# Ordering of the last tile's softmax statistics on the scalar engine in a hand-synchronised graph-attention layer

A Trainium2 kernel in raw Bass, reviewed for correctness before it was run.

## The reference

~~~python
import numpy as np
import jax
import jax.numpy as jnp
def _softmax(x, axis=-1):
    return jax.nn.softmax(x, axis=axis)
def _gelu(x):
    return jax.nn.gelu(x, approximate=True)
def _silu(x):
    return jax.nn.silu(x)
def _sigmoid(x):
    return jax.nn.sigmoid(x)
def _layernorm(x, axis=-1, eps=1e-5):
    m = jnp.mean(x, axis=axis, keepdims=True)
    v = jnp.var(x, axis=axis, keepdims=True)
    return (x - m) / jnp.sqrt(v + eps)
def _scatter_add(tgt, idx, src, axis=0):
    return tgt.at[idx].add(src)
def _segment_sum(src, seg, n):
    return jax.ops.segment_sum(src, seg, n)
kernel_name = 'mk_adj_resnorm_d1_adj_128_1341cc'
def setup_inputs(seed: int = 0):
    np.random.seed(seed)
    _w = jnp.asarray
    def _rec_inputs():
        import jax
        import jax.numpy as jnp
        _gk = jax.random.key(seed)
        x = -0.000929 + 1 * jax.random.normal(jax.random.fold_in(_gk, 1), (8192, 128), jnp.float32)
        _a = jax.random.bernoulli(jax.random.fold_in(_gk, 2), 0.00390625, (8192, 8192))
        _a = jnp.logical_or(_a, jnp.swapaxes(_a, -1, -2))
        _a = jnp.logical_or(_a, jnp.eye(8192, dtype=bool))
        adj = _a.astype(jnp.int32)
        return x, adj
    x, adj = _rec_inputs()
    def _L0_gnn_setup():
        import jax, jax.numpy as jnp
        import numpy as np
        N = 8192
        IN = 128
        OUT = 128
        THR = 0.0001
        ALPHA = 0.2
        NEG = -1000000000.0
        key = jax.random.key(seed)
        k1, k2, k3, k4 = jax.random.split(key, 4)
        inp = jax.random.normal(k1, (N, IN), jnp.float32)
        W = jax.random.normal(k2, (IN, OUT), jnp.float32) * (1.414 * np.sqrt(2.0 / (IN + OUT)))
        a = jax.random.normal(k3, (2 * OUT, 1), jnp.float32) * (1.414 * np.sqrt(2.0 / (2 * OUT + 1)))
        adj = jax.random.randint(k4, (N, N), 0, 2, jnp.int32)
        return {'input': inp, 'W': W, 'a': a, 'adj': adj, 'M': N}
    _L0_gnn_all = _L0_gnn_setup()
    _L0_gnn_in = {k: v for k, v in _L0_gnn_all.items() if k in ('W', 'a', )}
    del _L0_gnn_all
    return {
        "x": x,
        "adj": adj,
        "L0_gnn_W": _L0_gnn_in["W"],
        "L0_gnn_a": _L0_gnn_in["a"],
    }
def reference(x, adj, L0_gnn_W, L0_gnn_a):
    import jax
    import jax.numpy as jnp
    def _L0_gnn_ref(input, W, a, adj, M):
        import jax, jax.numpy as jnp
        import numpy as np
        N = 8192
        IN = 128
        OUT = 128
        THR = 0.0001
        ALPHA = 0.2
        NEG = -1000000000.0
        h = input @ W
        a_src = a[:OUT, 0]
        a_dst = a[OUT:, 0]
        e = jax.nn.leaky_relu((h[:M] @ a_src)[:, None] + (h @ a_dst)[None, :], negative_slope=ALPHA)
        valid = (adj[:M] > 0) & (h.sum(axis=1) != 0)[None, :]
        att = jax.nn.softmax(jnp.where(valid, e, NEG), axis=1)
        att = jnp.where(valid, att, 0.0)
        L = valid.sum(axis=1).astype(h.dtype)
        top = att.max(axis=1)
        attention = jnp.where(att >= THR, att, 0.0) * L[:, None]
        attention = jnp.where((top > THR)[:, None], attention, 0.0)
        h_prime = attention @ h
        return jax.nn.elu(h[:M] + h_prime)
    x = _layernorm(x + _L0_gnn_ref(x, L0_gnn_W, L0_gnn_a, adj, 8192), axis=-1)
    return x
_drawn_inputs = setup_inputs
def setup_inputs(seed=0):
    import zlib
    import numpy as np
    out = dict(_drawn_inputs(seed))
    spreads = {}
    factors = {}
    for name, (base, spread) in spreads.items():
        noise = np.random.default_rng([zlib.crc32(name.encode()), seed]).standard_normal(out[name].shape)
        drawn = base * np.exp(spread * noise) if base else spread * noise
        out[name] = jnp.asarray(drawn.astype(out[name].dtype))
    for name, factor in factors.items():
        out[name] = (out[name] * factor).astype(out[name].dtype)
    return out
~~~

## The kernel before

This version failed with a data race:

~~~text
RaceCondition: Single-core race (core 0)
WRITE(stats) without proper synchronization with prior op READ(stats) which is Pool instruction #491, but this WRITE is only synchronized with Pool instructions through #490.
Prior Instruction I-380 :  PL TensorScalarPtr out=[dt.float32@gate_set+4:[[6, 128], [1, 1]]] in=[dt.float32@gate_set+3:[[6, 128], [1, 1]], 0.0001, dt.float32@stats_set+5:[[6, 128], [1, 1]]] op0=AluOpType.is_gt reverse0=False op1=AluOpType.mult reverse1=False apply_transpose=False is_tensor_scalar_addr=False is_scalar_tensor_tensor=False is_tensor_tensor_scan=False negate_second_output=False  update:S[gate_link]++1
Current Instruction I-998 : ACT Activation out=[dt.float32@addends_set+20:[[24, 128], [1, 4]], dt.float32@stats_set+5:[[6, 128], [1, 1]]] in=[dt.float32@n_inv_set+4:[[8, 128], [1, 4]], dt.float32@consts_set+3:[[4, 128], [1, 1]], -1, 0] func=ActivationFunctionType.Identity  update:S[stats_ready]++1
~~~

~~~python
import concourse.bass as bass
from concourse import mybir
from contextlib import ExitStack
def graph_attention_layer(nc, x, adj, W, a, q_dram, out):
    fp32, u8, i32 = mybir.dt.float32, mybir.dt.uint8, mybir.dt.int32
    ALU = mybir.AluOpType
    ACT = mybir.ActivationFunctionType
    AX = mybir.AxisListType
    N, F = x.shape
    P = 128
    F3 = F + 3
    NT = N // P
    CH = 2048
    NCH = N // CH
    TC = 4096
    NTC = N // TC
    GB = 8
    GC = GB * P
    NG = N // GC
    GPC = CH // GC
    GPT = TC // GC
    NTR = 2
    AHEAD = 3
    NPT = 4
    XB = 4
    XC = XB * P
    NX = NT // XB
    NXB = 4
    ALPHA, THR, EPS = 0.2, 1e-4, 1e-5
    BIG = float(2 ** 60)
    x_tiles = x.rearrange("(t p) f -> t p f", p=P)
    x_steps = x.rearrange("(s t p) f -> s p t f", t=XB, p=P)
    q_flat = q_dram.rearrange("t p -> (t p)")
    adj_tiles = adj.rearrange("(t p) n -> t p n", p=P)
    out_tiles = out.rearrange("(t p) f -> t p f", p=P)
    ctx = ExitStack()
    with ctx:
        def sb(name, shape, dt=fp32):
            return ctx.enter_context(nc.sbuf_tensor(name, shape, dt))
        def sem(name):
            return ctx.enter_context(nc.semaphore(name))
        ident = sb("ident", [P, P])
        ones = sb("ones", [1, P])
        W_sb = sb("W_sb", [P, F3])
        WT_sb = sb("WT_sb", [P, P])
        a3 = sb("a3", [P, 3])
        h_sb = sb("h_sb", [P, NT, F3])
        s_col, d_col, sum_col = (h_sb[:, :, F + i:F + i + 1].rearrange("p t a -> p (t a)")
                                 for i in range(3))
        q_row = sb("q_row", [P, N])
        adj_sb = sb("adj_sb", [P, NCH, CH], i32)
        w_sb = sb("w_sb", [P, 2, CH])
        p_sb = sb("p_sb", [P, 2, N])
        pT = sb("pT", [P, NPT, GC])
        xT = pT[:, 0, :].rearrange("p (s c) -> p s c", s=2)
        x_in = p_sb[:, 1, 0:NXB * XC].rearrange("p (s t f) -> p s t f", s=NXB, t=XB)
        n_inv = sb("n_inv", [P, 2, NCH])
        d_max = sb("d_max", [P, 2])
        K_sb = sb("K_sb", [P, 2])
        q_col = sb("q_col", [P, NT])
        qT_sb = sb("qT_sb", [NT, P])
        r_bias = sb("r_bias", [P, NT])
        max_c = sb("max_c", [P, 2, NCH])
        row_max = sb("row_max", [P, 2])
        shift = sb("shift", [P, 2])
        sum_c = sb("sum_c", [P, 2, NCH])
        stats = sb("stats", [P, 2, 3])
        addends = sb("addends", [P, 2, 3, NCH])
        gate = sb("gate", [P, 2, 3])
        hp_sb = sb("hp_sb", [P, 2, F])
        g_sb = sb("g_sb", [P, 2, F])
        neg = sb("neg", [P, 2, F])
        e_neg = sb("e_neg", [P, 2, F])
        x_res = sb("x_res", [P, 2, F])
        y_sb = sb("y_sb", [P, 2, F])
        elu = sb("elu", [P, 2, 2, F])
        spread = sb("spread", [P, 2, 2, F])
        consts = sb("consts", [P, 4])
        rs = sb("rs", [P, 2, 10])
        o_sb = sb("o_sb", [P, 2, F])
        tr_ps = [ctx.enter_context(nc.psum_tensor(f"tr_ps{i}", [P, GC], fp32)) for i in range(NTR)]
        acc_ps = [ctx.enter_context(nc.psum_tensor(f"acc_ps{i}", [P, 512], fp32)) for i in range(2)]
        h_ps = [ctx.enter_context(nc.psum_tensor(f"h_ps{i}", [P, 512], fp32)) for i in range(2)]
        xT_ps = [tr_ps[i][:, 0:512] for i in range(2)]
        hs_ps = [[h_ps[i][:, 0:2 * F3], tr_ps[i][:, 512:512 + 2 * F3]] for i in range(2)]
        k_ps = acc_ps[1]
        w_ps = acc_ps[0]
        passed = sem("passed")
        consts_zeroed = sem("consts_zeroed")
        consts_ready = sem("consts_ready")
        weights_loaded = sem("weights_loaded")
        WT_done = sem("WT_done")
        WT_copied = sem("WT_copied")
        Wa_done = sem("Wa_done")
        Wa_copied = sem("Wa_copied")
        x_loaded = [sem(f"x_loaded{i}") for i in range(NXB)]
        xT_done = sem("xT_done")
        xT_copied = sem("xT_copied")
        first_mm = sem("first_mm")
        h_copied = sem("h_copied")
        adj_loaded = [sem(f"adj_loaded{c}") for c in range(NCH)]
        adj_used = sem("adj_used")
        inv_ready = sem("inv_ready")
        masked_ready = sem("masked_ready")
        rowmax_ready = sem("rowmax_ready")
        dmax_done = sem("dmax_done")
        dmaxT_done = sem("dmaxT_done")
        dtop_done = sem("dtop_done")
        dtop_spread = sem("dtop_spread")
        K_ready = sem("K_ready")
        q_link = sem("q_link")
        qT_done = sem("qT_done")
        qT_copied = sem("qT_copied")
        q_stored = sem("q_stored")
        q_loaded = [sem(f"q_loaded{c}") for c in range(NCH)]
        bias_ready = sem("bias_ready")
        shift_ready = sem("shift_ready")
        relu_done = sem("relu_done")
        exp_done = sem("exp_done")
        stats_ready = sem("stats_ready")
        gate_link = sem("gate_link")
        gate_ready = sem("gate_ready")
        thr_done = sem("thr_done")
        tr_done = sem("tr_done")
        evac_done = sem("evac_done")
        mm_done = sem("mm_done")
        g_ready = sem("g_ready")
        hp_ready = sem("hp_ready")
        neg_ready = sem("neg_ready")
        recip_ready = sem("recip_ready")
        eneg_ready = sem("eneg_ready")
        xres_loaded = [sem(f"xres_loaded{i}") for i in range(2)]
        y_link = sem("y_link")
        y_ready = sem("y_ready")
        root_link = sem("root_link")
        rs_ready = sem("rs_ready")
        out_ready = sem("out_ready")
        out_stored = [sem(f"out_stored{i}") for i in range(2)]
        block = ctx.enter_context(nc.Block())
        def wait_apart(eng, *waits):
            for semaphore, value in waits:
                eng.wait_ge(semaphore, value)
            eng.sem_inc(passed, 1)
        def slots(eng, slot, last_lag, ahead=0, head=4):
            def straight(k):
                slot(k, k % 2, lambda lag: 0 <= k - lag < NT)
            for k in range(head):
                straight(k)
            with eng.Fori(head // 2, NT // 2 - ahead) as i:
                for u in range(2):
                    slot(i * 2 + u, u, lambda lag: True)
            for k in range(NT - 2 * ahead, NT + last_lag):
                straight(k)
        @block.sync
        def _(sp):
            sp.dma_start(W_sb[:, 0:F], W).then_inc(weights_loaded, 16)
            sp.dma_start(a3[:, 0:1], a[0:F, :]).then_inc(weights_loaded, 16)
            sp.dma_start(a3[:, 1:2], a[F:2 * F, :]).then_inc(weights_loaded, 16)
            for s in range(NXB):
                sp.dma_start(x_in[:, s, :, :], x_steps[s]).then_inc(x_loaded[s], 16)
            with sp.Fori(1, NX // NXB) as i:
                for b in range(NXB):
                    sp.wait_ge(xT_done, i * NXB + (b + 1 - NXB))
                    sp.dma_start(x_in[:, b, :, :], x_steps[bass.ds(i * NXB + b, 1)]
                                 .rearrange("s p t f -> p (s t) f")).then_inc(x_loaded[b], 16)
            for c in range(NCH):
                sp.dma_start(adj_sb[:, c, :], adj_tiles[0, :, c * CH:(c + 1) * CH])\
                  .then_inc(adj_loaded[c], 16)
            sp.wait_ge(qT_copied, 1)
            sp.dma_start(q_dram, qT_sb[:, :]).then_inc(q_stored, 16)
            sp.wait_ge(q_stored, 16)
            for c in range(NCH):
                sp.dma_start(q_row[:, c * CH:(c + 1) * CH],
                             q_flat[c * CH:(c + 1) * CH].partition_broadcast(P))\
                  .then_inc(q_loaded[c], 16)
            def slot(k, u, live):
                v = 1 - u
                for c in range(NCH):
                    if live(0) and not (isinstance(k, int) and k == 0):
                        sp.wait_ge(adj_used, k * NCH + (c + 1 - NCH))
                        sp.dma_start(adj_sb[:, c, :],
                                     adj_tiles[bass.ds(k, 1), :, c * CH:(c + 1) * CH]
                                     .rearrange("t p n -> (t p) n"))\
                          .then_inc(adj_loaded[c], 16)
                    if c == 0 and live(3):
                        if not isinstance(k, int) or k >= 5:
                            sp.wait_ge(y_ready, k - 4)
                        sp.dma_start(x_res[:, v, :], x_tiles[bass.ds(k - 3, 1)]
                                     .rearrange("t p f -> (t p) f")).then_inc(xres_loaded[v], 16)
                    if c == 1 and live(6):
                        sp.wait_ge(out_ready, k - 5)
                        sp.dma_start(out_tiles[bass.ds(k - 6, 1)].rearrange("t p f -> (t p) f"),
                                     o_sb[:, u, :]).then_inc(out_stored[u], 16)
            slots(sp, slot, 6, head=6)
            for u in range(2):
                sp.wait_ge(out_stored[u], 16 * (NT // 2))
        @block.gpsimd
        def _(pool):
            nc.gpsimd.memset(ident[:, :], 0.0).then_inc(consts_zeroed, 1)
            nc.gpsimd.memset(ones[:, :], 1.0).then_inc(consts_ready, 1)
            nc.gpsimd.memset(a3[:, 2:3], 1.0).then_inc(consts_ready, 1)
            for i, value in enumerate((EPS, -EPS / 2, 1.5, float(CH))):
                nc.gpsimd.memset(consts[:, i:i + 1], value).then_inc(consts_ready, 1)
            pool.wait_ge(consts_zeroed, 1)
            nc.gpsimd.affine_select(out=ident[:, :], in_=ident[:, :], compare_op=ALU.not_equal,
                                    fill=1.0, base=0, pattern=[[-1, P]], channel_multiplier=1)\
              .then_inc(consts_ready, 1)
            def slot(k, u, live):
                v = 1 - u
                if live(1):
                    wait_apart(pool, (recip_ready, k))
                    nc.gpsimd.tensor_scalar(gate[:, v, 1:2], gate[:, v, 0:1], THR, stats[:, v, 2:3],
                                            ALU.is_gt, ALU.mult).then_inc(gate_link, 1)
                    pool.wait_ge(gate_link, k)
                    nc.gpsimd.tensor_tensor(gate[:, v, 2:3], gate[:, v, 1:2], gate[:, v, 0:1],
                                            ALU.mult).then_inc(gate_ready, 1)
                if live(2):
                    pool.wait_ge(hp_ready, k - 1)
                    nc.gpsimd.tensor_tensor(g_sb[:, u, :], hp_sb[:, u, :],
                                            h_sb[:, bass.ds(k - 2, 1), 0:F].rearrange("p a f -> p (a f)"),
                                            ALU.add).then_inc(g_ready, 1)
                    wait_apart(pool, (g_ready, k - 1))
                    nc.gpsimd.tensor_scalar(neg[:, u, :], g_sb[:, u, :], 0.0, 0.0, ALU.min, ALU.add)\
                      .then_inc(neg_ready, 1)
                if live(3):
                    j = k - 3
                    nc.gpsimd.tensor_scalar(elu[:, v, 0, :], g_sb[:, v, :], 0.0, -1.0, ALU.max, ALU.add)\
                      .then_inc(y_link, 1)
                    pool.wait_ge(y_link, j * 2 + 1)
                    pool.wait_ge(eneg_ready, k - 2)
                    nc.gpsimd.tensor_tensor(elu[:, v, 1, :], elu[:, v, 0, :], e_neg[:, v, :], ALU.add)\
                      .then_inc(y_link, 1)
                    pool.wait_ge(y_link, j * 2 + 2)
                    if isinstance(k, int):
                        pool.wait_ge(xres_loaded[v], 16 * (j // 2 + 1))
                    else:
                        pool.wait_ge(xres_loaded[v], (j + (1 if u == 0 else 2)) * 8)
                    nc.gpsimd.tensor_tensor(y_sb[:, v, :], elu[:, v, 1, :], x_res[:, v, :], ALU.add)\
                      .then_inc(y_ready, 1)
                if live(4):
                    j = k - 4
                    if not isinstance(k, int):
                        wait_apart(pool, (rs_ready, k - 3), (out_stored[u], (j - u) * 8))
                    else:
                        pool.wait_ge(rs_ready, k - 3)
                        if j >= 2:
                            pool.wait_ge(out_stored[u], 16 * (j // 2))
                    nc.gpsimd.tensor_scalar(o_sb[:, u, :], y_sb[:, u, :], rs[:, u, 1:2], rs[:, u, 9:10],
                                            ALU.add, ALU.mult).then_inc(out_ready, 1)
            slots(pool, slot, 4, head=6)
        @block.scalar
        def _(act):
            nc.scalar.preload_act_table_set("natural_log_exp_and_others")
            act.wait_ge(consts_ready, 7)
            act.wait_ge(WT_done, 1)
            nc.scalar.copy(WT_sb[:, :], w_ps[:, 0:P]).then_inc(WT_copied, 1)
            act.wait_ge(Wa_done, 1)
            nc.scalar.copy(W_sb[:, F:F3], w_ps[:, 128:131]).then_inc(Wa_copied, 1)
            def first(s, u, peeled):
                act.wait_ge(xT_done, s + 1)
                if not peeled:
                    act.wait_ge(first_mm, s - 1)
                nc.scalar.copy(xT[:, u, :], xT_ps[u]).then_inc(xT_copied, 1)
            for s in range(2):
                first(s, s, True)
            with act.Fori(1, NX // 2) as i:
                for u in range(2):
                    first(i * 2 + u, u, False)
            def relu(k, u, c):
                nc.scalar.activation(p_sb[:, u, c * CH:(c + 1) * CH], q_row[:, c * CH:(c + 1) * CH],
                                     ACT.Relu, bias=r_bias[:, bass.ds(k, 1)],
                                     scale=-(1 - ALPHA) / ALPHA).then_inc(relu_done, 1)
            act.wait_ge(bias_ready, 1)
            for c in range(NCH):
                act.wait_ge(q_loaded[c], 16)
                relu(0, 0, c)
            def exp(k, u, c):
                pc = p_sb[:, u, c * CH:(c + 1) * CH]
                nc.scalar.activation(pc, pc, ACT.Exp, bias=shift[:, u:u + 1],
                                     accum_out=sum_c[:, u, c:c + 1]).then_inc(exp_done, 1)
            def evac(k, g):
                n = k * NG + g
                act.wait_ge(tr_done, n + 1)
                if not isinstance(n, int) or n >= NPT:
                    act.wait_ge(mm_done, n + (1 - NPT))
                nc.scalar.copy(pT[:, g % NPT, :], tr_ps[g % NTR][:, :]).then_inc(evac_done, 1)
            def root(u, to, values, function=ACT.Identity, **kw):
                nc.scalar.activation(rs[:, u, to:to + 1], values, function, **kw).then_inc(root_link, 1)
            def stat(u, to, values, **kw):
                nc.scalar.activation(addends[:, u, to, :], values, ACT.Identity,
                                     accum_out=stats[:, u, to:to + 1], **kw).then_inc(stats_ready, 1)
            def sums(k, u):
                act.wait_ge(exp_done, (k + 1) * NCH)
                stat(u, 0, sum_c[:, u, :])
                stat(u, 1, sum_c[:, u, :], scale=THR)
                stat(u, 2, n_inv[:, u, :], scale=-1.0, bias=consts[:, 3:4])
            def slot(k, u, live):
                v = 1 - u
                if live(0):
                    act.wait_ge(rowmax_ready, k + 1)
                    nc.scalar.mul(shift[:, u:u + 1], row_max[:, u:u + 1], -1.0).then_inc(shift_ready, 1)
                    act.wait_ge(shift_ready, k + 1)
                    exp(k, u, 0)
                last = isinstance(k, int) and k == NT - 1
                if last:
                    for c in range(1, NCH):
                        exp(k, u, c)
                    sums(k, u)
                if live(3):
                    act.wait_ge(neg_ready, k - 2)
                    nc.scalar.activation(e_neg[:, v, :], neg[:, v, :], ACT.Exp).then_inc(eneg_ready, 1)
                for c in range(NCH):
                    if live(0) and c + 1 < NCH and not last:
                        exp(k, u, c + 1)
                    if live(1):
                        for g in range(c * GPC, (c + 1) * GPC):
                            evac(k - 1, g)
                    if live(-1):
                        relu(k + 1, v, c)
                    if c == 0 and live(2):
                        act.wait_ge(mm_done, (k - 1) * NG)
                        act.wait_ge(gate_ready, k - 1)
                        nc.scalar.activation(hp_sb[:, u, :], acc_ps[u][:, 0:F], ACT.Identity,
                                             scale=gate[:, u, 2:3]).then_inc(hp_ready, 1)
                    if c == 1 and live(4):
                        act.wait_ge(y_ready, k - 3)
                        nc.scalar.activation(spread[:, u, 0, :], y_sb[:, u, :], ACT.Identity,
                                             accum_out=rs[:, u, 0:1]).then_inc(root_link, 1)
                        act.wait_ge(root_link, (k - 4) * 9 + 1)
                        root(u, 1, rs[:, u, 0:1], scale=-1.0 / F)
                    if c == 2 and live(4):
                        act.wait_ge(root_link, (k - 4) * 9 + 2)
                        nc.scalar.activation(spread[:, u, 1, :], y_sb[:, u, :], ACT.Square,
                                             bias=rs[:, u, 1:2], accum_out=rs[:, u, 2:3])\
                          .then_inc(root_link, 1)
                    if c == 3 and live(4):
                        act.wait_ge(root_link, (k - 4) * 9 + 3)
                        root(u, 3, rs[:, u, 2:3], scale=1.0 / F, bias=consts[:, 0:1])
                        root(u, 4, rs[:, u, 2:3], scale=-0.5 / F, bias=consts[:, 1:2])
                        act.wait_ge(root_link, (k - 4) * 9 + 4)
                        root(u, 5, rs[:, u, 3:4], ACT.Ln)
                if live(4):
                    act.wait_ge(root_link, (k - 4) * 9 + 6)
                    root(u, 6, rs[:, u, 5:6], ACT.Exp, scale=-0.5)
                if live(0) and not last:
                    sums(k, u)
                if live(4):
                    act.wait_ge(root_link, (k - 4) * 9 + 7)
                    root(u, 7, rs[:, u, 6:7], scale=rs[:, u, 6:7])
                    act.wait_ge(root_link, (k - 4) * 9 + 8)
                    root(u, 8, rs[:, u, 7:8], scale=rs[:, u, 4:5], bias=consts[:, 2:3])
                    act.wait_ge(root_link, (k - 3) * 9)
                    nc.scalar.activation(rs[:, u, 9:10], rs[:, u, 8:9], ACT.Identity,
                                         scale=rs[:, u, 6:7]).then_inc(rs_ready, 1)
            slots(act, slot, 4, ahead=1)
        @block.vector
        def _(dve):
            def first(s, u):
                dve.wait_ge(first_mm, s + 1)
                for half in range(2):
                    nc.vector.tensor_copy(h_sb[:, bass.ds(s * XB + half * 2, 2), :],
                                          hs_ps[u][half].rearrange("p (t f) -> p t f", t=2))\
                      .then_inc(h_copied, 1)
            with dve.Fori(0, NX // 2) as i:
                for u in range(2):
                    first(i * 2 + u, u)
            dve.wait_ge(h_copied, NX * 2)
            nc.vector.tensor_reduce(d_max[:, 0:1], d_col,
                                    AX.X, ALU.max).then_inc(dmax_done, 1)
            dve.wait_ge(dmaxT_done, 1)
            nc.vector.tensor_reduce(d_max[0:1, 1:2], k_ps[0:1, 0:P], AX.X, ALU.max).then_inc(dtop_done, 1)
            dve.wait_ge(dtop_spread, 1)
            nc.vector.tensor_scalar(K_sb[:, 0:1], k_ps[:, P:P + 1], ALPHA / BIG, None, ALU.mult)\
              .then_inc(K_ready, 1)
            nc.vector.tensor_scalar(K_sb[:, 1:2], k_ps[:, P:P + 1], (1 - ALPHA) / BIG, None, ALU.mult)\
              .then_inc(K_ready, 1)
            dve.wait_ge(K_ready, 2)
            nc.vector.tensor_scalar(q_col[:, :], d_col,
                                    -ALPHA / BIG, K_sb[:, 0:1], ALU.mult, ALU.add).then_inc(q_link, 1)
            dve.wait_ge(q_link, 1)
            nc.vector.scalar_tensor_tensor(out=q_col[:, :],
                                           in0=sum_col,
                                           scalar=0.0, in1=q_col[:, :],
                                           op0=ALU.is_equal, op1=ALU.max).then_inc(q_link, 1)
            nc.vector.tensor_scalar(r_bias[:, :], s_col,
                                    (1 - ALPHA) / BIG, K_sb[:, 1:2], ALU.mult, ALU.add)\
              .then_inc(bias_ready, 1)
            dve.wait_ge(qT_done, 1)
            nc.vector.tensor_copy(qT_sb[:, :], k_ps[0:NT, 2 * P:3 * P]).then_inc(qT_copied, 1)
            def slot(k, u, live):
                v = 1 - u
                def w_pass(c):
                    dve.wait_ge(adj_loaded[c], (k + 1) * 16)
                    if isinstance(k, int) and k == 0:
                        dve.wait_ge(q_loaded[c], 16)
                    if c >= 2:
                        wait_apart(dve, (masked_ready, k * NCH + (c - 1)))
                    nc.vector.scalar_tensor_tensor(
                        out=w_sb[:, c % 2, :], in0=adj_sb[:, c, :], scalar=0.0,
                        in1=q_row[:, c * CH:(c + 1) * CH], op0=ALU.is_le, op1=ALU.max,
                        accum_out=n_inv[:, u, c:c + 1]).then_inc(adj_used, 1)
                def logits(c):
                    cols = slice(c * CH, (c + 1) * CH)
                    wait_apart(dve, (adj_used, k * NCH + (c + 1)), (relu_done, k * NCH + (c + 1)))
                    nc.vector.tensor_tensor_reduce(
                        out=p_sb[:, u, cols], in0=p_sb[:, u, cols], in1=w_sb[:, c % 2, :],
                        scale=BIG, scalar=-4.0 * BIG, op0=ALU.subtract, op1=ALU.max,
                        accum_out=max_c[:, u, c:c + 1]).then_inc(masked_ready, 1)
                if live(0):
                    for c in range(0, NCH, 2):
                        w_pass(c)
                        w_pass(c + 1)
                        logits(c)
                        logits(c + 1)
                if live(0):
                    dve.wait_ge(masked_ready, (k + 1) * NCH)
                    nc.vector.tensor_reduce(row_max[:, u:u + 1], max_c[:, u, :], AX.X, ALU.max)\
                      .then_inc(rowmax_ready, 1)
                if live(1):
                    dve.wait_ge(stats_ready, k * 3)
                    nc.vector.reciprocal(gate[:, v, 0:1], stats[:, v, 0:1]).then_inc(recip_ready, 1)
                    for c in range(NTC):
                        pc = p_sb[:, v, c * TC:(c + 1) * TC]
                        nc.vector.scalar_tensor_tensor(out=pc, in0=pc, scalar=stats[:, v, 1:2], in1=pc,
                                                       op0=ALU.is_ge, op1=ALU.mult).then_inc(thr_done, 1)
            slots(dve, slot, 1)
        @block.tensor
        def _(pe):
            pe.wait_ge(consts_ready, 7)
            pe.wait_ge(weights_loaded, 48)
            nc.tensor.transpose(w_ps[:, 0:P], W_sb[:, 0:F], ident[:, :]).then_inc(WT_done, 1)
            pe.wait_ge(WT_copied, 1)
            nc.tensor.matmul(w_ps[:, 128:131], WT_sb[:, :], a3[:, :], start=True, stop=True)\
              .then_inc(Wa_done, 1)
            pe.wait_ge(Wa_copied, 1)
            def first(s, b, loads):
                u = b % 2
                pe.wait_ge(x_loaded[b], loads * 16)
                if not isinstance(s, int) or s >= 2:
                    pe.wait_ge(xT_copied, s - 1)
                for t in range(XB):
                    last = nc.tensor.transpose(xT_ps[u][:, t * P:(t + 1) * P],
                                               x_in[:, b, t, :], ident[:, :])
                last.then_inc(xT_done, 1)
                if not isinstance(s, int) or s >= 1:
                    pe.wait_ge(xT_copied, s)
                    if not isinstance(s, int) or s >= 3:
                        pe.wait_ge(h_copied, (s - 2) * 2)
                    products_of_x(1 - u)
            def products_of_x(u):
                for t in range(XB):
                    last = nc.tensor.matmul(hs_ps[u][t // 2][:, (t % 2) * F3:(t % 2 + 1) * F3],
                                            xT[:, u, t * P:(t + 1) * P], W_sb[:, :],
                                            start=True, stop=True)
                last.then_inc(first_mm, 1)
            for s in range(NXB):
                first(s, s, 1)
            with pe.Fori(1, NX // NXB) as i:
                for b in range(NXB):
                    first(i * NXB + b, b, i + 1)
            pe.wait_ge(xT_copied, NX)
            pe.wait_ge(h_copied, (NX - 2) * 2)
            products_of_x((NX - 1) % 2)
            pe.wait_ge(dmax_done, 1)
            nc.tensor.transpose(k_ps[0:1, 0:P], d_max[:, 0:1], ident[:, :]).then_inc(dmaxT_done, 1)
            pe.wait_ge(dtop_done, 1)
            nc.tensor.matmul(k_ps[:, P:P + 1], ones[:, :], d_max[0:1, 1:2], start=True, stop=True)\
              .then_inc(dtop_spread, 1)
            pe.wait_ge(q_link, 2)
            nc.tensor.transpose(k_ps[0:NT, 2 * P:3 * P], q_col[:, :], ident[:, :]).then_inc(qT_done, 1)
            def tile(k, u, peeled):
                def transposes(g):
                    n = k * NG + g
                    if g % GPT == 0:
                        pe.wait_ge(thr_done, k * NTC + (g // GPT + 1))
                    if not peeled or n >= NTR:
                        pe.wait_ge(evac_done, n + (1 - NTR))
                    for b in range(GB):
                        at = g * GC + b * P
                        last = nc.tensor.transpose(tr_ps[g % NTR][:, b * P:(b + 1) * P],
                                                   p_sb[:, u, at:at + P], ident[:, :])
                    last.then_inc(tr_done, 1)
                def products(g):
                    pe.wait_ge(evac_done, k * NG + (g + 1))
                    if g == 0 and (not peeled or k >= 2):
                        pe.wait_ge(hp_ready, k - 1)
                    for b in range(GB):
                        j = g * GB + b
                        last = nc.tensor.matmul(acc_ps[u][:, 0:F], pT[:, g % NPT, b * P:(b + 1) * P],
                                                h_sb[:, j, 0:F], start=(j == 0), stop=(j == NT - 1))
                    last.then_inc(mm_done, 1)
                for g in range(NG + AHEAD):
                    if g < NG:
                        transposes(g)
                    if g >= AHEAD:
                        products(g - AHEAD)
            for k in range(2):
                tile(k, k, True)
            with pe.Fori(1, NT // 2) as i:
                for u in range(2):
                    tile(i * 2 + u, u, False)
_INS = ["x", "adj", "L0_gnn_W", "L0_gnn_a"]
def kernel(**inputs):
    import numpy as _np
    import concourse.bacc as _bacc
    from concourse import mybir as _mybir
    from concourse.bass_utils import run_bass_kernel_spmd as _run
    nc = _bacc.Bacc("TRN2", target_bir_lowering=False, num_devices=1)
    arrays, args = {}, []
    for name in _INS:
        array = _np.ascontiguousarray(inputs[name])
        arrays[f"in_{name}"] = array
        args.append(nc.dram_tensor(f"in_{name}", array.shape, _mybir.dt.from_np(array.dtype),
                                   kind="ExternalInput").ap())
    shape = inputs["x"].shape
    q_dram = nc.dram_tensor("q_dram", (shape[0] // 128, 128), _mybir.dt.float32).ap()
    out = nc.dram_tensor("out_dram", shape, _mybir.dt.float32, kind="ExternalOutput").ap()
    graph_attention_layer(nc, *args, q_dram, out)
    r = _run(nc, [arrays], core_ids=[0])
    return r.results[0]["out_dram"]
~~~

## The change

The kernel computes a thresholded graph-attention layer with ELU, residual and layer norm as a software pipeline over 64 row tiles, with two-deep buffers and hand-placed semaphores on five engines. For the last tile the scalar engine runs all its exponentials first and then sums the row statistics at once, ahead of the rest of its slot. The change makes the scalar engine wait on `gate_ready` before those early sums, so that the slot of `stats` used two tiles earlier has been consumed by GpSimd before it is written again.

~~~diff
--- before.py
+++ after.py
@@ -304,8 +304,9 @@
                 last = isinstance(k, int) and k == NT - 1
                 if last:
                     for c in range(1, NCH):
                         exp(k, u, c)
+                    act.wait_ge(gate_ready, k - 1)
                     sums(k, u)
                 if live(3):
                     act.wait_ge(neg_ready, k - 2)
                     nc.scalar.activation(e_neg[:, v, :], neg[:, v, :], ACT.Exp).then_inc(eneg_ready, 1)
~~~

## The check

The check is the build for the chip, then a run in the instruction-level simulator with its race detector on. The run must end, and the outputs must be finite and agree with the reference within bounds. The ways it can end:

A. it passes
B. a data race: two accesses to the same memory (SBUF, PSUM or DRAM) that nothing orders, a PSUM bank conflict among them
C. a semaphore race: a wait that different increments can meet, or an increment or clear that is not ordered with a wait and can change what the wait sees
D. deadlock or hang: instructions wait on each other for ever, whether the build finds the cycle, the simulator stops, or the run times out
E. NaN or inf turns up in an output or on the way
F. wrong values: finite, but they differ from the reference by more than the check allows
G. a read of memory that was never written or still holds another tile's data, or an access out of bounds
H. the build refuses the kernel: no space, an operand or instruction that the hardware rules do not allow, or a check of the builder such as low-precision accumulation
I. the chip stops the program with an error

## The review, before the run

**The reported race.** `stats_set+5` is `stats[:, 1, 2]`. Its writer is ACT in `stat(u, 2, ...)`. Its reader is Pool in `tensor_scalar(gate[:, v, 1:2], ..., stats[:, v, 2:3], ...)`.

In an ordinary slot `sums(k, u)` runs at the end, after the `c == 0` branch has passed `act.wait_ge(gate_ready, k - 1)`. Only k = 63 calls `sums` before that branch.

The "through #490" in the message fits k = 63. SP slot 63 waits `out_ready` 58, the final Pool instruction of slot 61, before loading later adjacency chunks. DVE uses those chunks and then signals `rowmax_ready` 64 to ACT. #491 is therefore the next Pool instruction, the gate of tile 61 in slot 62.

**The new wait.** `gate_ready` rises once per tile, so tile j brings it to j+1. At k = 63 the wait is for 62, which is tile 61, the previous user of u = 1. That increment sits on the `tensor_tensor` that follows the reader of `stats` on Pool, and Pool waits `gate_link` between the two. The reader has finished when ACT proceeds.

**The other `stats` columns.** Columns 0 and 1 are read by DVE in its slot 62. ACT has already waited `rowmax_ready` 64, raised in DVE slot 63. Safe.

**Deadlock.** Pool's gate of tile 61 needs `recip_ready` 62, which needs `stats_ready` 186 from ACT slot 61. The preceding Pool slot 61 needs `hp_ready` 60, `eneg_ready` 59 and `rs_ready` 58, all raised by ACT slot 61 or earlier. Nothing depends on ACT slot 63, and the same value was already awaited later in that slot.

**What runs after the old failure point.** This part deserves the least trust, since the earlier run stopped before it.
- `gate[:, 1, 0]`: DVE rewrites it in slot 64 after `stats_ready` 192. ACT now raises that only after `gate_ready` 62, so Pool's reads for tile 61 are ordered. The same omission would have raced here as well.
- `gate[:, 1, 1]`: Pool slot 64 follows `recip_ready` 64, which carries the same chain.
- `gate[:, 1, 2]`: ACT's read for tile 61 is covered by Pool's `hp_ready` 62 in slot 63.
- `p_sb[:, 1]`: thresholding follows `stats_ready` 192, and `sums` waits `exp_done` 256 = 64·4.
- `hp_sb`: in slots 64 and 65 ACT waits `gate_ready` 63 and 64, past Pool's reads two slots before.
- `neg` and `e_neg`: Pool slot 63 waits `eneg_ready` 61; ACT slots 64 to 66 wait `neg_ready` 62 to 64. Each covers the earlier user.
- `rs` and `y_sb`: ACT slot k waits `y_ready` k−3, which follows Pool's `o_sb` two slots back. Pool waits `rs_ready` before `y_sb` is reused.
- `x_res`: SP loads tiles 61 to 63 in slots 64 to 66 after `y_ready` 60 to 62. Pool's wait for tile 61 is 16·31 = 496, matching 31 odd tiles loaded.
- `o_sb`: Pool waits 16·(j//2), so tile 63 waits 496 and tile 61 is stored. SP's tail runs to slot 69 and ends on 512 = 16·32 per parity.
- PSUM: tiles 62 and 63 are in the regular PE loop, with `evac_done`, `mm_done` and `hp_ready` guards unchanged.
- `root_link`: nine increments per tile match the waits up to `(k - 3) * 9`.

**Semaphore races.** `gate_ready` has one writer, Pool, in order. At most one DMA per `xres_loaded` or `out_stored` semaphore is in flight.

**Numerics.** `q` is α(dmax−d)/2^60, and ReLU gives (1−α)·relu(s+d)/2^60. Their scaled difference is the logit up to a row constant. A masked entry is about −1.15e18, whose exponential is 0. The identity diagonal keeps rows non-empty. The row maximum has exponential 1, so 1/Z equals `top`. The count L comes from CH − `n_inv`, which relies on `accum_out` summing; that is the remaining value risk. The Ln/Exp root has one Newton step with variance plus EPS above zero. A threshold flip moves a result by about 1e-4·L·h, which is small.

**Build.** One more wait in a form already used elsewhere.

Chances: A 0.89, B 0.04, C 0.01, D 0.01, E 0.01, F 0.03, G 0.005, H 0.003, I 0.002

Forecast: A

## The result

The version passed the check.

## Why

**The decisive pair of runs.** The version without the new line stopped on `stats`; the version with it passed. Nothing else differs, so `act.wait_ge(gate_ready, k - 1)` removed the reported race.

**Which trip raced.** `stats_set+5` is `stats[:, 1, 2]`, so the writing slot has u = 1. The form of the write, from `n_inv` with scale -1, is `stat(u, 2, ...)`. For k = 63 this is the last tile, whose `sums(k, u)` runs in the `if last:` branch, ahead of the `gate_ready` wait in the `c == 0` branch. In every other slot from 2 on `sums` comes after that wait; slots 0 and 1 have no earlier user of their half of `stats`.

**Why the value is right.** `gate_ready` rises once per tile, so tile j leaves it at j + 1. At k = 63 the wait is for 62, which means tile 61, the previous user of parity 1. The increment sits on the Pool product that follows `pool.wait_ge(gate_link, k)`. `gate_link` is raised by the instruction that reads `stats[:, v, 2:3]`, so that read is finished before ACT writes.

**Slips around it (not run).**
- `k - 2` would accept 61, which is tile 60 and the other parity; the race would remain.
- `k + 1` would ask for tile 63's gate. That gate needs `recip_ready`, which needs the `stats_ready` increments that ACT raises only after this wait. ACT would hang.
- The wait placed after `sums(k, u)` would guard nothing.

**Why no deadlock.** In Pool's code the gate of tile 61 comes in slot 62, behind slot 61. Slot 61 needs `hp_ready` 60, `eneg_ready` 59 and `rs_ready` 58, all raised by ACT's slot 61 or earlier. The gate itself needs `recip_ready` 62, which needs `stats_ready` 186 = 62·3 from ACT's slot 61. ACT waits in slot 63, so nothing it holds back is needed.

**The other columns of `stats`.** DVE reads columns 0 and 1 for tile 61 in its slot 62. ACT's slot 63 starts with `act.wait_ge(rowmax_ready, k + 1)`, raised in DVE's slot 63. DVE runs in order, and the earlier run raised nothing on these two columns, which `sums` writes first.

**A second place the line protects.** DVE's `reciprocal` in slot 64 rewrites `gate[:, 1, 0]`, which Pool read for tile 61. DVE waits `stats_ready` 192 = 64·3, and ACT raises the last of these only after `gate_ready` 62. By reading, the old order lacked this link too; no run above shows that race, because the earlier one stopped first.

**The drain.** `gate[:, 1, 2]`, `hp_sb`, `x_res` and `o_sb` have guards of their own for the writes of slots 64 and later: `hp_ready`, `gate_ready`, `y_ready` and `out_stored`. The passing run covers them.

**Values.** The pass shows finite outputs within bounds. It confirms the use of `accum_out` as a sum, the masking by `BIG` and the logarithm-exponential root as the simulator models them. It does not show the margin or how many attention weights lie near `THR`.

**What is not settled.** The Pool number #491 counts instructions not all visible in the listing, so it is supporting evidence only. The parity, the column and the single position of the early `sums` carry the identification.

## On a chip

The pass does not show how the chip's table-based `Exp` moves attention weights across `THR`: the Trainium skill's page "ScalarE: Activation LUTs" gives `exp` a budget of 400 ULP and calls the results inside budget but far from fp32-exact. Whether any row sits close enough to the threshold to matter is shown by nothing above.

## The review in hindsight

The forecast was right. The step that decided it was the count that ties `gate_ready` 62 to tile 61, together with the check that the increment follows the reader through `gate_link`. Following Pool's slot 61 back to ACT's slot 61 then closed the deadlock question, and walking the drain slots covered what the earlier run never reached.

One citation is right but does not name the write it guards. For `neg` the review says "Pool slot 63 waits `eneg_ready` 61". In Pool's code the write of `neg` is in the `live(2)` block, ahead of `pool.wait_ge(eneg_ready, k - 2)` in the `live(3)` block, so that wait cannot guard the write of the same slot. It guards the write of the next slot: slot 64 writes `neg` for tile 62, and `eneg_ready` 61 is tile 60, the previous user of parity 0.

Tying the race to k = 63 rests on the parity in `stats_set+5` and on the early `sums`; the number #490 is, as the review puts it, a fit.

## What to carry to other kernels

When a peeled last trip moves a write ahead of its usual place, list the waits that the write used to come after and check that each still comes before it, is covered by another wait that comes before it, or orders nothing that the write or what waits on its increment touches. Take the value from the tile that last used the same buffer slot, and confirm that the increment can come only after the actual read has completed. Then trace the holder back to show that it needs nothing the waiter has yet to do.
